# Token embedding, causal rotary attention, and a top-two mixture-of-experts feed-forward layer

A Trainium2 kernel in raw Bass, and a series of changes to it. Each change is traced through the code, then its result is given.

Sixteen sequences of 128 tokens are handled as eight pairs, in a software pipeline written as one unrolled loop per engine. Pool gathers embedding rows and computes inverse roots with `power`. The Tensor engine writes transposes and products to PSUM banks, the Scalar engine copies and exponentiates them, and the Vector engine normalises, adds residuals and routes tokens. In the loops `X_BANK`, bank 4, serves in turn the `xn` transposes, the `expert_transposes`, gate scores and place counts, the transposed attention output and the output projection, and counting semaphores such as `s_proj`, `s_res` and `s_place` hand it from one use to the next. After the loops, routed rows scattered to `x_rows` are processed by expert slots and returned through `y_rows`.

## The inputs

The reference program's inputs, by name, type and shape:

~~~text
x: int32 [16, 128]
mask_BS_i2_0: int32 [16, 128]
L0_tok_W_word: float32 [30522, 256]
L0_tok_W_pos: float32 [128, 256]
L0_tok_W_seg: float32 [3, 256]
L0_tok_gamma: float32 [256]
L0_tok_beta: float32 [256]
L0_attn_Wq: float32 [256, 256]
L0_attn_Wkv: float32 [128, 256]
L0_attn_Wproj: float32 [256, 256]
L0_ffn_W_gate: float32 [256, 8]
L0_ffn_b_gate: float32 [8]
L0_ffn_W1: float32 [8, 256, 256]
L0_ffn_b1: float32 [8, 256]
L0_ffn_W2: float32 [8, 256, 256]
L0_ffn_b2: float32 [8, 256]
~~~

## The kernel

This version passes the check below. Parts that the changes do not touch are left out, as marked.

~~~python
from contextlib import ExitStack
import numpy as np
import concourse.bass as bass
from concourse import mybir
ALU = mybir.AluOpType
ACT = mybir.ActivationFunctionType
F32 = mybir.dt.float32
F32R = mybir.dt.float32r
BF16 = mybir.dt.bfloat16
I32 = mybir.dt.int32
U32 = mybir.dt.uint32
AX_X = mybir.AxisListType.X
P = 128
SEQS = 16
PAIRS = SEQS // 2
D = 256
KC = D // P
HEADS, KVH, HD = 16, 4, 16
REP = HEADS // KVH
QK = (HEADS + KVH) * HD
QKV = QK + KVH * HD
EXPERTS, TOPK = 8, 2
TOKENS = SEQS * P
CAP = TOKENS + P
SLOTS = TOKENS * TOPK // P + EXPERTS - 1
SPARE = EXPERTS - 1
ROW = D + 2
NO_TOKEN = float(1 << 20)
LN_EPS, NORM_EPS, TOK_EPS = 1e-5, 1e-6, 1e-6
MASKED = -30000.0
PADV = 160
LN_STEPS, NORM_STEPS, ROPE_STEPS, STAGE_STEPS = 14, 6, 3, 4
ROUTE_STEPS, CHOSEN_STEPS, TABLE_STEPS = 9, 2, 12
XBUF, YBUF, CBUF, RBUF = 4, 4, 8, 2
C_ID, C_COS, C_SIN = 0, 128, 144
C_ECAP, C_EID = 160, 168
C_SLOT = 176
C_THR = C_SLOT + SLOTS
C_TRI = C_THR + SEQS
C_TOK = C_TRI + EXPERTS * EXPERTS
C_HALF = C_TOK + SEQS
C_WIDTH = C_HALF + 2
B_ID, B_BEFORE, B_ONES, B_MASK = 0, 128, 256, 384
B_WIDTH = 384 + REP * P
LOADED = 13
class SlotValues:
    def __init__(self, nc, table, engine, max_val):
        self.nc, self.table, self.engine, self.max_val, self.values = nc, table, engine, max_val, {}
# ... lines 49 to 56 left out
def attention_moe_program(nc, x_idx, seg_idx, w_word, w_pos, w_seg, gamma, beta, w_qkv, w_proj,
                          w_gate, b_gate, w1, b1, w2, b2, consts, consts_bf, out):
    x_rows = nc.dram_tensor("x_rows", (EXPERTS * CAP + SPARE * P, ROW), F32).ap()
    y_rows = nc.dram_tensor("y_rows", (TOPK * TOKENS, D), F32).ap()
    with ExitStack() as ctx:
        def sb(name, shape, dt=F32):
            return ctx.enter_context(nc.sbuf_tensor(name, shape, dt))
        def sem(name):
            return ctx.enter_context(nc.semaphore(name))
# ... lines 66 to 70 left out
        bg = sb("bg", [P, EXPERTS])
        widx = sb("widx", [P, SEQS], I32)
        sidx = sb("sidx", [P, SEQS], I32)
        h = sb("h", [P, SEQS, D])
        rows = sb("rows", [P, 2 * RBUF, ROW])
        raw = sb("raw", [P, KC, EXPERTS, D])
        wq_hi = sb("wq_hi", [P, KC, QKV], F32R)
# ... lines 78 to 102 left out
        kst = sb("kst", [P, 2, 2, KVH, 4 * HD], F32R)
        vz = sb("vz", [P, 2, 2, KVH * PADV])
        kpad = sb("kpad", [P, 2, KVH, P], F32R)
        qT = sb("qT", [P, 2, 2, REP * P], F32R)
# ... lines 107 to 123 left out
        dest = sb("dest", [P, SEQS, TOPK], I32)
        pad_rows = sb("pad_rows", [P, ROW])
        bn3 = sb("bn3", [P, 2, 6])
        mv3 = sb("mv3", [P, 2, 2])
        rstd3 = sb("rstd3", [P, 2])
        var3 = sb("var3", [P, 2])
        cnt = sb("cnt", [P, EXPERTS])
        over = sb("over", [P, EXPERTS, SEQS])
        tiles = sb("tiles", [P, EXPERTS])
        before_e = sb("before_e", [P, EXPERTS, EXPERTS])
        ends = sb("ends", [P, EXPERTS])
        slot_e = sb("slot_e", [P, SLOTS])
        slot_0 = sb("slot_0", [P, SLOTS])
        slot_r = sb("slot_r", [P, SLOTS])
        slot_row = sb("slot_row", [P, SLOTS], I32)
        slot_col = sb("slot_col", [P, SLOTS], I32)
        pad_row = sb("pad_row", [P, EXPERTS], I32)
        second = sb("second", [P, YBUF])
        to_row = sb("to_row", [P, YBUF], I32)
        ps = ctx.enter_context(nc.psum_tensor("ps", [P, 8, 512], F32))
        s_const = sem("s_const")
        s_widx, s_sidx = sem("s_widx"), sem("s_sidx")
        s_pos = [sem(f"s_pos{n}") for n in range(5)]
        s_word = [sem(f"s_word{t}") for t in range(SEQS)]
        s_emb = [sem(f"s_emb{t}") for t in range(SEQS)]
        s_wraw = sem("s_wraw")
        s_w1raw, s_w2raw = sem("s_w1raw"), sem("s_w2raw")
        s_hi, s_split_hi, s_split = sem("s_hi"), sem("s_split_hi"), sem("s_split")
        s_filled, s_half, s_seen0, s_nred, s_root = sem("s_filled"), sem("s_half"), sem("s_seen0"), sem("s_nred"), sem("s_root")
        s_qhi = sem("s_qhi")
        s_place, s_picked, s_rstd3 = sem("s_place"), sem("s_picked"), sem("s_rstd3")
        s_init = sem("s_init")
        s_ln = sem("s_ln")
        s_rstd = sem("s_rstd")
        s_xn = sem("s_xn")
        s_xTp, s_xThi, s_xTlo = sem("s_xTp"), sem("s_xThi"), sem("s_xTlo")
        s_qkv = sem("s_qkv")
        s_sq, s_rope, s_norm, s_v = sem("s_sq"), sem("s_rope"), sem("s_norm"), sem("s_v")
        s_stage = sem("s_stage")
        s_kTp, s_kT = sem("s_kTp"), sem("s_kT")
        s_qTp, s_qT = sem("s_qTp"), sem("s_qT")
        s_score, s_prob = sem("s_score"), sem("s_prob")
        s_pv, s_yd = sem("s_pv"), sem("s_yd")
        s_ydT, s_y = sem("s_ydT"), sem("s_y")
        s_yTp, s_yThi, s_yTlo = sem("s_yTp"), sem("s_yThi"), sem("s_yTlo")
        s_proj, s_res = sem("s_proj"), sem("s_res")
        s_ln3, s_x2 = sem("s_ln3"), sem("s_x2")
        s_x2Tp, s_x2T = sem("s_x2Tp"), sem("s_x2T")
        s_gate, s_route, s_chosen, s_before, s_dest = (sem("s_gate"), sem("s_route"), sem("s_chosen"),
# ... lines 173 to 187 left out
        def bc(ap, n, axis):
            ap = ap.unsqueeze(axis)
            shape = list(ap.shape)
            shape[axis] = n
            return ap.broadcast_to(shape)
        def part(t, *shape):
            flat = t.rearrange("p a c -> p (a c)") if len(t.shape) == 3 else t.rearrange("p b a c -> p (b a c)")
            return flat[:, 0:shape[0] * shape[1]].rearrange("p (m n) -> p m n", m=shape[0])
        past, past_n = part(qcos, SLOTS, EXPERTS), part(qsin, SLOTS, EXPERTS)
        slot_x, slot_y, hid = part(vz, XBUF, ROW), part(yd, YBUF, D), y
        prob_f = prob.rearrange("p a g n -> p (a g n)")
        b1_f, b2_f = prob_f[:, 0:EXPERTS * D], prob_f[:, EXPERTS * D:2 * EXPERTS * D]
        coming = raw.rearrange("p k e d -> p (k e d)").rearrange("p (c k d) -> p c k d", c=CBUF, k=TOPK)
        POS = [(0, 2), (2, 4), (4, 8), (8, 12), (12, SEQS)]
        def bank(n, cols=512):
            return ps[:, n, 0:cols]
        S_BANK, Q_BANK, X_BANK, V_BANK, QKV_BANK = 0, 2, 4, 5, 6
        qk_ps = ps[:, QKV_BANK:QKV_BANK + 2, 0:QK]
        v_ps = ps[:, QKV_BANK:QKV_BANK + 2, QK:QKV].rearrange("p a (g d) -> p a g d", d=HD)
        y_ps = ps[:, Q_BANK:Q_BANK + 2, :].rearrange("p a (s c) -> p a s c", c=2 * HD)
        vz_v = vz.rearrange("p b a (g c) -> p b a g c", c=PADV)
        qk_n = qsin.rearrange("p a n -> p (a n)")
        q_n = qk_n[:, 0:2 * HEADS * HD].rearrange("p (s d) -> p s d", d=HD)
        k_n = qk_n[:, 2 * HEADS * HD:].rearrange("p (s d) -> p s d", d=HD)
        def q_stage(b):
            v = qst[:, b].rearrange("p a s (c l d) -> p (a s) c l d", c=2, l=2)
            return v[:, :, :, 0], v[:, :, :, 1]
        raw_f = raw.rearrange("p k e d -> p (k e d)")
        w1_f = [w1_hi.rearrange("p k n -> p (k n)"), w1_lo.rearrange("p k n -> p (k n)")]
        w2_f = [w2_hi.rearrange("p k n -> p (k n)"), w2_lo.rearrange("p k n -> p (k n)")]
        PIECES = PAIRS // 2
        PIECE = KC * EXPERTS * D // PIECES
        ITERATIONS = range(-2, PAIRS + 2)
        def live(p):
            return 0 <= p < PAIRS
        def write_padding(eng, first, end):
            eng.wait_ge(s_padrow, 1)
            for e in range(first, end):
                at = eng.value_load(pad_row[0:1, e:e + 1], min_val=e * CAP, max_val=e * CAP + TOKENS)
                eng.dma_start(x_rows[bass.ds(at, P), :], pad_rows[:]).then_inc(s_pads, 16)
        block = ctx.enter_context(nc.Block())
        @block.sync
        def _(sp):
            sp.dma_start(widx[:], x_idx).then_inc(s_widx, 16)
            def positions(n):
                a, b = POS[n]
                sp.dma_start(h[:, a:b, :], bc(w_pos, b - a, 1)).then_inc(s_pos[n], 16)
            positions(0)
            sp.dma_start(sidx[:], seg_idx).then_inc(s_sidx, 16)
            sp.dma_start(raw_f[:, 0:KC * QKV].rearrange("p (k n) -> p k n", k=KC),
                         w_qkv.rearrange("(k p) n -> p k n", p=P)).then_inc(s_wraw, 16)
            positions(1)
            sp.dma_start(gam[:], gamma.partition_broadcast(P)).then_inc(s_const, 16)
            sp.dma_start(bet[:], beta.partition_broadcast(P)).then_inc(s_const, 16)
            sp.wait_ge(s_emb[1], 16)
            positions(2)
            sp.wait_ge(s_emb[3], 16)
            for n in range(3, len(POS)):
                positions(n)
            sp.wait_ge(s_hi, 4)
            for k in range(KC):
                sp.dma_start(raw[:, k], w1.rearrange("e (k p) d -> k p e d", p=P)[k]).then_inc(s_w1raw, 16)
            sp.wait_ge(s_split, 8)
            for k in range(KC):
                sp.dma_start(raw[:, k], w2.rearrange("e (k p) d -> k p e d", p=P)[k]).then_inc(s_w2raw, 16)
            sp.wait_ge(s_pv, 2 * PAIRS)
            sp.dma_start(b1_f, b1.rearrange("e d -> (e d)").partition_broadcast(P)).then_inc(s_bias, 16)
            sp.dma_start(b2_f, b2.rearrange("e d -> (e d)").partition_broadcast(P)).then_inc(s_bias, 16)
            write_padding(sp, 0, 4)
            sp.wait_ge(s_table, TABLE_STEPS)
            slot_at = SlotValues(nc, slot_row, mybir.EngineType.SP, EXPERTS * CAP + (SPARE - 1) * P)
            def load_slot(s, n):
                sp.dma_start(slot_x[:, n, :], x_rows[bass.ds(slot_at(s), P), :]).then_inc(s_slot[n], 16)
            slot_at(0)
            sp.wait_ge(s_pads, 16 * (EXPERTS + 1))
            for n in range(RBUF):
                sp.wait_ge(s_scat[n], 16 * 2 * TOPK * (PAIRS // RBUF))
            for s in range(XBUF):
                load_slot(s, s)
            for s in range(XBUF, SLOTS):
                sp.wait_ge(s_sxp, s - XBUF + 1)
                sp.wait_ge(s_to, s - XBUF + 1)
                load_slot(s, s % XBUF)
            for n in range(YBUF):
                sp.wait_ge(s_sent[n], 16 * len(range(n, SLOTS, YBUF)))
            back = y_rows.rearrange("(k t p) d -> t p k d", k=TOPK, p=P)
            for t in range(SEQS):
                n = t % CBUF
                if t >= CBUF:
                    sp.wait_ge(s_mix, 2 * (t - CBUF + 2 - t % 2))
                sp.dma_start(coming[:, n], back[t]).then_inc(s_back[n], 16)
        @block.gpsimd
        def _(pool):
            def gather(t, table, idx, done):
                nc.gpsimd.indirect_dma_start(
                    out=h[:, t, :], out_offset=None, in_=table,
                    in_offset=bass.IndirectOffsetOnAxis(ap=idx[:, t:t + 1], axis=0),
                    compute_op=ALU.add).then_inc(done, 16)
            def words(t):
                pool.wait_ge(s_pos[max(n for n, (a, b) in enumerate(POS) if a <= t)], 16)
                gather(t, w_word, widx, s_word[t])
            def segments(t):
                pool.wait_ge(s_word[t], 16)
                gather(t, w_seg, sidx, s_emb[t])
            pool.wait_ge(s_widx, 16)
            for t in range(2):
                words(t)
            nc.gpsimd.memset(half[:], -0.5).then_inc(s_half, 1)
            pool.wait_ge(s_sidx, 16)
            for t in range(2):
                segments(t)
            for t in range(2, 4):
                words(t)
            pool.wait_ge(s_half, 1)
            def power(out_ap, in_ap, done):
                nc.gpsimd.tensor_tensor(out_ap, in_ap, half[:, 0:2], ALU.pow).then_inc(done, 1)
            for i in ITERATIONS:
                if live(i - 2) and i <= PAIRS:
                    pool.wait_ge(s_ln3, 5 * (i - 1))
                    power(rstd3[:], var3[:], s_rstd3)
                if live(i + 2):
                    p = i + 2
                    pool.wait_ge(s_ln, LN_STEPS * p + 5)
                    power(rstd[:], var_e[:], s_rstd)
                for t in (2 * (i + 3), 2 * (i + 3) + 1):
                    if 4 <= t < SEQS:
                        words(t)
                if i == -2:
                    nc.gpsimd.memset(kpad[:].bitcast(F32), 0.0).then_inc(s_init, 1)
                if live(i + 1):
                    pool.wait_ge(s_rope, ROPE_STEPS * (i + 2))
                    nc.gpsimd.tensor_tensor(qcos[:], qcos[:], qsin[:], ALU.add).then_inc(s_add, 1)
                if live(i + 2):
                    pool.wait_ge(s_ln, LN_STEPS * p + 14)
                    power(rstd[:], var_e[:], s_rstd)
                for t in (2 * (i + 3), 2 * (i + 3) + 1):
                    if t < SEQS:
                        segments(t)
                if i == -2:
                    nc.gpsimd.memset(vz[:], 0.0).then_inc(s_filled, 1)
                    nc.gpsimd.memset(pad_rows[:, 0:D], 0.0).then_inc(s_filled, 1)
                    nc.gpsimd.memset(pad_rows[:, D:D + 1], NO_TOKEN).then_inc(s_filled, 1)
                    nc.gpsimd.memset(pad_rows[:, D + 1:ROW], 0.0).then_inc(s_filled, 1)
                    pool.wait_ge(s_filled, 4)
                    nc.gpsimd.memset(vz_v[:, :, :, :, HD:HD + 1], 1.0).then_inc(s_init, 1)
                if live(i + 1):
                    p = i + 1
                    q_hi, q_lo = q_stage(p % 2)
                    pool.wait_ge(s_qhi, p + 1)
                    nc.gpsimd.tensor_tensor(q_lo, bc(q_n, 2, 2), q_hi.bitcast(F32), ALU.subtract).then_inc(s_qlo, 1)
                if live(i - 2):
                    if i == PAIRS:
                        pool.wait_ge(s_ln3, 5 * PAIRS)
                        power(rstd3[:], var3[:], s_rstd3)
                    p = i - 2
                    pool.wait_ge(s_dest, p + 1)
                    for t in (2 * p, 2 * p + 1):
                        for k in range(TOPK):
                            nc.gpsimd.indirect_dma_start(
                                out=x_rows, out_offset=bass.IndirectOffsetOnAxis(ap=dest[:, t, k:k + 1], axis=0),
                                in_=rows[:, t % (2 * RBUF), :], in_offset=None).then_inc(s_scat[p % RBUF], 16)
            def send(s, n):
                nc.gpsimd.indirect_dma_start(
                    out=y_rows, out_offset=bass.IndirectOffsetOnAxis(ap=to_row[:, n:n + 1], axis=0),
                    in_=slot_y[:, n, :], in_offset=None, bounds_check=TOPK * TOKENS - 1,
                    oob_is_err=False).then_inc(s_sent[n], 16)
            for s in range(SLOTS):
                pool.wait_ge(s_ys, s + 1)
                pool.wait_ge(s_to, s + 1)
                send(s, s % YBUF)
        @block.tensor
        def _(pe):
            def split_product(out_ap, lhs, rhs, start=True, stop=True):
                n = len(lhs)
                for k in range(n):
                    (ah, al), (bh, bl) = lhs[k], rhs[k]
                    nc.tensor.matmul(out_ap, ah, bh, start=start and k == 0, stop=False)
                    nc.tensor.matmul(out_ap, ah, bl, start=False, stop=False)
                    last = nc.tensor.matmul(out_ap, al, bh, start=False, stop=stop and k == n - 1)
                return last
            def transpose_pair(n, src, done):
                for k in range(KC):
                    for a in range(2):
                        c = (2 * k + a) * P
                        last = nc.tensor.transpose(ps[:, n, c:c + P], src(a)[:, k * P:(k + 1) * P], ident)
                last.then_inc(done, 1)
            def q_transposes(p, a):
                for pr in range(2):
                    m = 4 * p + 2 * a + pr
                    if pr == 0:
                        pe.wait_ge(s_qlo, p + 1)
                    if m >= 2:
                        pe.wait_ge(s_qT, m - 1)
                    for j in range(REP):
                        two = qst[:, p % 2, a, 4 * j + 2 * pr:4 * j + 2 * pr + 2, :].rearrange("p s c -> p (s c)")
                        last = nc.tensor.transpose(ps[:, Q_BANK + pr, j * P:(j + 1) * P], two.bitcast(F32), ident)
                    last.then_inc(s_qTp, 1)
            def k_transposes(p):
                pe.wait_ge(s_stage, STAGE_STEPS * (p + 1))
                if p >= 1:
                    pe.wait_ge(s_yd, 2 * p)
                for a in range(2):
                    for pr in range(2):
                        c = (2 * a + pr) * P
                        keys = kst[:, p % 2, a, 2 * pr:2 * pr + 2, :].rearrange("p g c -> p (g c)").bitcast(F32)
                        last = nc.tensor.transpose(ps[:, V_BANK, c:c + P], keys, ident)
                last.then_inc(s_kTp, 1)
# ... lines 395 to 407 left out
            def values(p, a, groups):
                if groups[0] == 0 and a == 0:
                    pe.wait_ge(s_kT, 2 * (p + 1))
                    pe.wait_ge(s_v, p + 1)
                    pe.wait_ge(s_init, 2)
                if groups[0] == 0 and a == 1:
                    pe.wait_ge(s_yd, 2 * p + 1)
                for g in groups:
                    pe.wait_ge(s_prob, 8 * p + 4 * a + g + 1)
                    ins = nc.tensor.matmul(bank(V_BANK), vz[:, p % 2, a, g * P:(g + 1) * P], prob[:, a, g, :],
                                           start=(g == 0), stop=(g == KVH - 1))
                    if g == KVH - 1:
                        ins.then_inc(s_pv, 1)
            def gate(p, n):
                pe.wait_ge(s_x2T, p + 1)
                for a in range(2):
                    for k in range(KC):
                        last = nc.tensor.matmul(ps[:, n, EXPERTS * a:EXPERTS * (a + 1)], x2T[:, k, a, :],
                                                wg[:, k, :], start=(k == 0), stop=(k == KC - 1))
                last.then_inc(s_gate, 1)
            def before(p, n):
                pe.wait_ge(s_chosen, CHOSEN_STEPS * (p + 1))
                o = ps[:, n, 0:2 * EXPERTS]
                nc.tensor.matmul(o, cb[:, B_BEFORE:B_BEFORE + P], chosen.rearrange("p a e -> p (a e)"),
                                 start=True, stop=False)
                nc.tensor.matmul(o, cb[:, B_ONES:B_ONES + P], seen.rearrange("p a e -> p (a e)"),
                                 start=False, stop=True).then_inc(s_before, 1)
            def output_transposes(p):
                for a in range(2):
                    pe.wait_ge(s_yd, 2 * p + a + 1)
                    if a == 0:
                        pe.wait_ge(s_qT, 4 * p + 6 if live(p + 1) else 4 * p + 4)
                    for j in range(REP):
                        last = nc.tensor.transpose(ps[:, Q_BANK + a, j * P:(j + 1) * P],
                                                   yd[:, a, j * P:(j + 1) * P], ident)
                    last.then_inc(s_ydT, 1)
            pe.wait_ge(s_const, 16 * 6)
            def expert_transposes(p, n):
                pe.wait_ge(s_x2, 2 * (p + 1))
                transpose_pair(n, lambda a: rows[:, 2 * (p % RBUF) + a, 0:D], s_x2Tp)
            def normalised_transposes(p):
                pe.wait_ge(s_y, 2 * (p + 1))
                if p == PAIRS - 1:
                    pe.wait_ge(s_res, p)
                elif p >= 1:
                    pe.wait_ge(s_place, p)
                transpose_pair(X_BANK, lambda a: y[:, a, :], s_yTp)
            def projection(p):
                pe.wait_ge(s_yTlo, p + 1)
                pe.wait_ge(s_yThi, p + 1)
                for a in range(2):
                    last = split_product(ps[:, X_BANK, a * D:(a + 1) * D],
                                         [(yT_hi[:, k, a, :], yT_lo[:, k, a, :]) for k in range(KC)],
                                         [(wp_hi[:, k, :], wp_lo[:, k, :]) for k in range(KC)])
                    last.then_inc(s_proj, 1)
            for i in range(-2, PAIRS):
                if live(i):
                    k_transposes(i)
                if live(i - 2):
                    projection(i - 2)
                if live(i):
                    q_transposes(i, 0)
                if live(i + 1):
                    pe.wait_ge(s_xn, 2 * (i + 2))
                    if live(i - 2):
                        pe.wait_ge(s_res, i - 1)
                    transpose_pair(X_BANK, lambda a: xn[:, (i + 1) % 2, a, :], s_xTp)
                if live(i):
                    scores(i, 0, range(0, 2))
                if live(i - 1):
                    output_transposes(i - 1)
                if live(i + 1):
                    pe.wait_ge(s_xTlo, i + 2)
                    pe.wait_ge(s_xThi, i + 2)
                    if i == -1:
                        pe.wait_ge(s_hi, 4)
                    if live(i):
                        pe.wait_ge(s_v, i + 1)
# ... lines 486 to 497 left out
                    if i >= 1:
                        pe.wait_ge(s_y, 2 * i)
                    q_transposes(i, 1)
                    values(i, 0, range(2, KVH))
                if live(i - 2):
                    gate(i - 2, X_BANK)
                if live(i):
                    scores(i, 1, range(0, KVH))
                    values(i, 1, range(0, 2))
                if live(i - 2):
                    before(i - 2, X_BANK)
                if live(i):
                    values(i, 1, range(2, 3))
                if live(i - 1):
                    normalised_transposes(i - 1)
                if live(i):
                    values(i, 1, range(3, KVH))
            output_transposes(PAIRS - 1)
            projection(PAIRS - 2)
            normalised_transposes(PAIRS - 1)
            expert_transposes(PAIRS - 2, S_BANK)
            projection(PAIRS - 1)
            gate(PAIRS - 2, S_BANK)
            before(PAIRS - 2, S_BANK)
            expert_transposes(PAIRS - 1, S_BANK + 1)
            gate(PAIRS - 1, S_BANK + 1)
            before(PAIRS - 1, S_BANK + 1)
            nc.tensor.matmul(ps[:, X_BANK, 0:EXPERTS], cb[:, B_ONES:B_ONES + P], seen[:, 1, :],
                             start=True, stop=False)
            nc.tensor.matmul(ps[:, X_BANK, 0:EXPERTS], cb[:, B_ONES:B_ONES + P], chosen[:, 1, :],
                             start=False, stop=True).then_inc(s_before_all, 1)
            SX, SH, ST, SY = 0, 2, 4, 6
            def slot_transposes(s, b, n):
                pe.wait_ge(s_slot[n], (s // XBUF + 1) * 16)
                if s >= 2:
                    pe.wait_ge(s_sxhi, s - 1)
# ... lines 534 to 574 left out
        def _(act):
# ... lines 576 to 582 left out
            def copy(out_ap, in_ap, done):
                nc.scalar.activation(out_ap, in_ap, ACT.Copy).then_inc(done, 1)
            def x_bank(n=X_BANK):
                return ps[:, n, :].rearrange("p (k a t) -> p k a t", k=KC, a=2)
# ... lines 587 to 593 left out
            def probabilities(p, a, groups):
                for g in groups:
                    m = 8 * p + 4 * a + g
                    act.wait_ge(s_score, m + 1)
                    if p >= 1 and g == 0:
                        act.wait_ge(s_pv, 2 * (p - 1) + a + 1)
                    nc.scalar.activation(prob[:, a, g, :], bank(S_BANK + g % 2), ACT.Exp,
                                         scale=float(HD) ** -0.5).then_inc(s_prob, 1)
            def outputs(p, a):
                act.wait_ge(s_pv, 2 * p + a + 1)
                if p >= 1:
                    act.wait_ge(s_ydT, 2 * (p - 1) + a + 1)
                copy(yd[:, a, :], bank(V_BANK), s_yd)
            def attention_input(p):
                act.wait_ge(s_xTp, p + 1)
                if p >= 1:
                    act.wait_ge(s_qkv, 2 * p)
                    act.wait_ge(s_xTlo, p)
                copy(xT_hi[:], x_bank(), s_xThi)
# ... lines 613 to 622 left out
            def squares_and_values(p):
                act.wait_ge(s_qkv, 2 * (p + 1))
                if p >= 1:
                    act.wait_ge(s_nred, p)
                nc.scalar.activation(sq[:], qk_ps, ACT.Square).then_inc(s_sq, 1)
                if p >= 2:
# ... lines 629 to 632 left out
            def roots(p):
                act.wait_ge(s_norm, NORM_STEPS * p + 1)
                nc.scalar.activation(lnss[:], ss[:], ACT.Ln).then_inc(s_root, 1)
                act.wait_ge(s_root, 2 * p + 1)
                nc.scalar.activation(nrm[:], lnss[:], ACT.Exp, scale=0.5).then_inc(s_root, 1)
            def expert_input(p, n):
                act.wait_ge(s_x2Tp, p + 1)
                if p >= 1:
                    act.wait_ge(s_gate, p)
                copy(x2T[:], x_bank(n), s_x2T)
            def projection_input(p):
                act.wait_ge(s_yTp, p + 1)
                if p >= 1:
                    act.wait_ge(s_proj, 2 * p)
                    act.wait_ge(s_yTlo, p)
                copy(yT_hi[:], x_bank(), s_yThi)
            for i in range(-2, PAIRS):
# ... lines 650 to 657 left out
                    squares_and_values(i + 1)
                if live(i):
                    probabilities(i, 0, range(2, KVH))
                if live(i + 1):
                    roots(i + 1)
                if live(i - 2):
                    expert_input(i - 2, X_BANK)
                if live(i):
                    q_copies(i, 1)
                    outputs(i, 0)
                    probabilities(i, 1, range(0, KVH))
                if live(i + 1):
                    act.wait_ge(s_stage, STAGE_STEPS * (i + 1) + 2)
                    if i >= 1:
                        act.wait_ge(s_qTp, 4 * i)
                    copy(q_stage((i + 1) % 2)[0], bc(q_n, 2, 2), s_qhi)
                if i == 0:
                    act.wait_ge(s_filled, 4)
                    act.dma_start(x_rows[EXPERTS * CAP:, :].rearrange("(n p) c -> p n c", p=P),
                                  bc(pad_rows[:], SPARE, 1)).then_inc(s_pads, 16)
                if live(i):
                    parts, c = (w1_f, w2_f)[i // PIECES], i % PIECES
                    act.wait_ge((s_w1raw, s_w2raw)[i // PIECES], 16 * KC)
                    copy(parts[0][:, c * PIECE:(c + 1) * PIECE], raw_f[:, c * PIECE:(c + 1) * PIECE], s_split_hi)
                if live(i - 1):
                    projection_input(i - 1)
                if live(i):
                    outputs(i, 1)
            projection_input(PAIRS - 1)
            expert_input(PAIRS - 2, S_BANK)
            expert_input(PAIRS - 1, S_BANK + 1)
            write_padding(act, 4, EXPERTS)
            def slot_copy(dst, n, done):
                copy(dst, ps[:, n, 0:D].rearrange("p (k t) -> p k t", k=KC), done)
            for s in range(-2, SLOTS):
# ... lines 693 to 712 left out
        def _(dve):
            V = nc.vector
            def lo_part(dst, n, hi, done):
                V.tensor_tensor(dst, ps[:, n, :].rearrange("p (k a t) -> p k a t", k=KC, a=2), hi.bitcast(F32),
                                ALU.subtract).then_inc(done, 1)
            dve.wait_ge(s_wraw, 32)
            for n, (hi, lo, a, b) in enumerate(((wq_hi, wq_lo, 0, KC * QKV), (wp_hi, wp_lo, KC * QKV, KC * (QKV + D)))):
                V.tensor_copy(hi.rearrange("p k n -> p (k n)"), raw_f[:, a:b]).then_inc(s_hi, 1)
                dve.wait_ge(s_hi, 2 * n + 1)
                V.tensor_tensor(lo.rearrange("p k n -> p (k n)"), raw_f[:, a:b],
                                hi.rearrange("p k n -> p (k n)").bitcast(F32), ALU.subtract).then_inc(s_hi, 1)
            V.memset(seen[:], 0.0).then_inc(s_seen0, 1)
            def low_weights(parts, c, high):
                a, b = c * PIECE, (c + 1) * PIECE
                dve.wait_ge(s_split_hi, high)
                V.tensor_tensor(parts[1][:, a:b], raw_f[:, a:b], parts[0][:, a:b].bitcast(F32), ALU.subtract).then_inc(s_split, 2)
# ... lines 729 to 736 left out
            def embedding_norms(p, step):
                base = LN_STEPS * p
                pair = h[:, 2 * p:2 * p + 2, :]
                if step == 0:
                    for a in range(2):
                        dve.wait_ge(s_emb[2 * p + a], 16)
                    statistics(lambda a: pair[:, a, :], bn, mv, var_e, TOK_EPS, s_ln, base)
                if step == 1:
                    if p == 0:
                        dve.wait_ge(s_const, 16 * 6)
                    for a in range(2):
                        V.scalar_tensor_tensor(pair[:, a, :], pair[:, a, :], mv[:, a, 0:1], gam[:], ALU.subtract,
                                               ALU.mult).then_inc(s_ln, 1)
                if step in (2, 3):
                    a = step - 2
                    dve.wait_ge(s_rstd, 2 * p + 1)
                    dve.wait_ge(s_ln, base + 6 + a)
                    V.scalar_tensor_tensor(pair[:, a, :], pair[:, a, :], rstd[:, a:a + 1], bet[:], ALU.mult,
                                           ALU.add).then_inc(s_ln, 1)
                if step in (4, 5):
                    a = step - 4
                    dve.wait_ge(s_ln, base + 8 + a)
                    V.bn_stats(bn[:, a, :], pair[:, a, :]).then_inc(s_ln, 1)
                if step == 6:
                    for a in range(2):
                        dve.wait_ge(s_ln, base + 10 + a)
                        V.bn_aggr(mv[:, a, :], bn[:, a, :]).then_inc(s_ln, 1)
                    dve.wait_ge(s_ln, base + 13)
                    V.tensor_scalar(var_e[:], mv[:, :, 1], LN_EPS, None, ALU.add).then_inc(s_ln, 1)
                if step == 7:
                    dve.wait_ge(s_rstd, 2 * p + 2)
                    if p >= 2:
                        dve.wait_ge(s_xTp, p - 1)
                    for a in range(2):
                        V.tensor_scalar(xn[:, p % 2, a, :], pair[:, a, :], mv[:, a, 0:1], rstd[:, a:a + 1],
                                        ALU.subtract, ALU.mult).then_inc(s_xn, 1)
# ... lines 773 to 783 left out
            def squared_norms(p):
                dve.wait_ge(s_sq, p + 1)
                V.tensor_reduce(ss[:], sq.rearrange("p a (s d) -> p (a s) d", d=HD), AX_X, ALU.add).then_inc(s_nred, 1)
            def guard(p):
                dve.wait_ge(s_nred, p + 1)
                V.tensor_scalar(ss[:], ss[:], 1e-18, None, ALU.max).then_inc(s_norm, 1)
            def heron(p, step):
                dve.wait_ge(s_norm, NORM_STEPS * p + 1 + step)
                if step == 0:
                    dve.wait_ge(s_root, 2 * p + 2)
                    ins = V.reciprocal(inv[:], nrm[:])
                if step == 1:
# ... lines 796 to 821 left out
            def normalise_outputs(p):
                dve.wait_ge(s_ydT, 2 * (p + 1))
                V.reciprocal(rden.rearrange("p (a s) -> p a s", a=2), y_ps[:, :, :, HD]).then_inc(s_y, 1)
                dve.wait_ge(s_y, 2 * p + 1)
                if p >= 1:
                    dve.wait_ge(s_yTp, p)
                V.tensor_tensor(heads(y[:]), y_ps[:, :, :, 0:HD], bc(rden.rearrange("p (a s) -> p a s", a=2), HD, 3),
                                ALU.mult).then_inc(s_y, 1)
            def residual(p):
                dve.wait_ge(s_proj, 2 * (p + 1))
                x = h[:, 2 * p:2 * p + 2, :]
                V.tensor_tensor(x, x, ps[:, X_BANK, :].rearrange("p (a d) -> p a d", a=2), ALU.add).then_inc(s_res, 1)
                dve.wait_ge(s_res, p + 1)
                statistics(lambda a: h[:, 2 * p + a, :], bn3, mv3, var3, LN_EPS, s_ln3, 5 * p)
            def expert_input(p):
                dve.wait_ge(s_rstd3, p + 1)
                if p >= RBUF:
                    dve.wait_ge(s_scat[p % RBUF], 16 * 2 * TOPK * (p // RBUF))
                for a in range(2):
                    V.tensor_scalar(rows[:, 2 * (p % RBUF) + a, 0:D], h[:, 2 * p + a, :], mv3[:, a, 0:1], rstd3[:, a:a + 1],
                                    ALU.subtract, ALU.mult).then_inc(s_x2, 1)
            def route(p, n):
                base, r = ROUTE_STEPS * p, 2 * (p % RBUF)
                dve.wait_ge(s_gate, p + 1)
                V.tensor_tensor(sco[:], ps[:, n, 0:2 * EXPERTS].rearrange("p (a e) -> p a e", a=2),
                                bc(bg[:], 2, 1), ALU.add).then_inc(s_route, 1)
                dve.wait_ge(s_route, base + 1)
                for a in range(2):
                    V.max(top[:, 2 * p + a, :], sco[:, a, :]).then_inc(s_route, 1)
                for a in range(2):
                    dve.wait_ge(s_route, base + 2 + a)
                    V.max_index(topi[:, a, :], top[:, 2 * p + a, :], sco[:, a, :]).then_inc(s_route, 1)
                dve.wait_ge(s_route, base + 5)
                V.tensor_copy(topf[:], topi[:, :, 0:TOPK]).then_inc(s_route, 1)
                V.tensor_copy(rows[:, r:r + 2, D], cf[:, C_TOK + 2 * p:C_TOK + 2 * p + 2]).then_inc(s_route, 1)
                V.tensor_copy(rows[:, r:r + 2, D + 1], topi[:, :, 0]).then_inc(s_route, 1)
                dve.wait_ge(s_route, base + 6)
                ids = bc(bc(cf[:, C_EID:C_EID + EXPERTS], TOPK, 1), 2, 1)
                V.tensor_tensor(pick[:], ids, bc(topf[:], EXPERTS, 3), ALU.is_equal).then_inc(s_route, 1)
                cbase = CHOSEN_STEPS * p
                if p == 0:
                    dve.wait_ge(s_seen0, 1)
                else:
                    dve.wait_ge(s_before, p)
                    V.tensor_tensor(seen[:, 0, :], seen[:, 1, :], chosen[:, 1, :], ALU.add).then_inc(s_seen0, 1)
                    dve.wait_ge(s_seen0, p + 1)
                dve.wait_ge(s_route, base + 9)
                V.tensor_tensor(chosen[:], pick[:, :, 0, :], pick[:, :, 1, :], ALU.add).then_inc(s_chosen, 1)
                dve.wait_ge(s_chosen, cbase + 1)
                V.tensor_tensor(seen[:, 1, :], seen[:, 0, :], chosen[:, 0, :], ALU.add).then_inc(s_chosen, 1)
            def places(p, n):
                dve.wait_ge(s_before, p + 1)
                V.tensor_tensor(place[:], ps[:, n, 0:2 * EXPERTS].rearrange("p (a e) -> p a e", a=2),
                                bc(cf[:, C_ECAP:C_ECAP + EXPERTS], 2, 1), ALU.add).then_inc(s_place, 1)
                dve.wait_ge(s_place, p + 1)
                V.tensor_tensor(picked[:], pick[:], bc(place[:], TOPK, 2), ALU.mult).then_inc(s_picked, 1)
                dve.wait_ge(s_picked, 2 * p + 1)
                V.tensor_reduce(destf[:], picked[:], AX_X, ALU.add).then_inc(s_picked, 1)
                dve.wait_ge(s_picked, 2 * p + 2)
                V.tensor_copy(dest[:, 2 * p:2 * p + 2, :], destf[:]).then_inc(s_dest, 1)
            def projection_input(p):
                dve.wait_ge(s_yThi, p + 1)
                if p >= 1:
                    dve.wait_ge(s_proj, 2 * p)
                lo_part(yT_lo[:], X_BANK, yT_hi[:], s_yTlo)
            for i in range(-2, PAIRS):
                p = i + 1
                if live(i - 2):
                    residual(i - 2)
                if live(p):
                    dve.wait_ge(s_xThi, p + 1)
                    if p >= 1:
                        dve.wait_ge(s_qkv, 2 * p)
                    lo_part(xT_lo[:], X_BANK, xT_hi[:], s_xTlo)
                if live(i - 2):
                    expert_input(i - 2)
                if live(i + 2):
                    embedding_norms(i + 2, 0)
                if live(i - 1):
                    normalise_outputs(i - 1)
                if live(i + 2):
                    embedding_norms(i + 2, 1)
                if live(p):
                    squared_norms(p)
                    rotate(p)
                    guard(p)
                for step in range(5):
                    if live(p):
                        heron(p, step)
                    if live(i + 2):
                        embedding_norms(i + 2, step + 2)
                if live(p):
                    stage(p)
                if live(i + 2):
                    embedding_norms(i + 2, 7)
                if live(i - 2):
                    route(i - 2, X_BANK)
                    places(i - 2, X_BANK)
                if live(i - 1):
                    projection_input(i - 1)
                if live(i):
                    low_weights((w1_f, w2_f)[i // PIECES], i % PIECES, i + 1)
            normalise_outputs(PAIRS - 1)
            residual(PAIRS - 2)
            expert_input(PAIRS - 2)
            projection_input(PAIRS - 1)
            residual(PAIRS - 1)
            route(PAIRS - 2, S_BANK)
            places(PAIRS - 2, S_BANK)
            expert_input(PAIRS - 1)
            route(PAIRS - 1, S_BANK + 1)
            places(PAIRS - 1, S_BANK + 1)
            steps = [0]
            def table(ins):
                ins.then_inc(s_table, 1)
                steps[0] += 1
                dve.wait_ge(s_table, steps[0])
            slots = cf[:, C_SLOT:C_SLOT + SLOTS]
            dve.wait_ge(s_before_all, 1)
            V.tensor_copy(cnt[:], ps[:, X_BANK, 0:EXPERTS]).then_inc(s_cnt, 1)
            dve.wait_ge(s_cnt, 1)
# ... lines 943 to 957 left out
            def slot_lo(dst, n, hi, done):
                V.tensor_tensor(dst, ps[:, n, 0:D].rearrange("p (k t) -> p k t", k=KC), hi.bitcast(F32),
                                ALU.subtract).then_inc(done, 1)
# ... lines 961 to 1005 left out
def constants():
# ... lines 1007 to 1010 left out
    cf[:, C_COS:C_COS + HD] = np.tile(np.cos(angle), 2)
# ... lines 1012 to 1022 left out
    cb[:, B_MASK:] = np.tile(np.where(np.arange(P)[:, None] > np.arange(P), MASKED, 0.0), REP)
    return cf, cb.astype(mybir.dt.np(BF16))
def kernel(**inputs):
# ... lines 1026 to 1032 left out
    arrays = {
        "x_idx": a["x"].T, "seg_idx": a["mask_BS_i2_0"].T, "w_word": a["L0_tok_W_word"], "w_pos": a["L0_tok_W_pos"],
        "w_seg": a["L0_tok_W_seg"], "gamma": a["L0_tok_gamma"], "beta": a["L0_tok_beta"], "w_qkv": w_qkv,
        "w_proj": w_proj, "w_gate": a["L0_ffn_W_gate"], "b_gate": a["L0_ffn_b_gate"], "w1": a["L0_ffn_W1"],
# ... lines 1037 to 1040 left out
    args = [nc.dram_tensor(k, v.shape, mybir.dt.from_np(v.dtype), kind="ExternalInput").ap() for k, v in arrays.items()]
    out = nc.dram_tensor("out", (SEQS, P, D), F32, kind="ExternalOutput").ap()
# ... lines 1043 to 1046 left out
~~~

## The check

Each version is built for the chip and then run in the instruction-level simulator with its race detector on. The run must end, and the outputs must be finite and agree with the reference within bounds. A version can fail by a data race (a PSUM bank conflict among them), a semaphore race, a deadlock, NaN or inf, wrong values, a read of memory that it has not written, or a refusal by the build. The simulator fills memory that was never written with NaN and refuses most reads of bytes that still belong to an earlier tile.

## Change 1, to the kernel above

~~~diff
--- before.py
+++ after.py
@@ -142,7 +142,7 @@
         to_row = sb("to_row", [P, YBUF], I32)
         ps = ctx.enter_context(nc.psum_tensor("ps", [P, 8, 512], F32))
         s_const = sem("s_const")
-        s_widx, s_sidx = sem("s_widx"), sem("s_sidx")
+        s_idx = sem("s_idx")
         s_pos = [sem(f"s_pos{n}") for n in range(5)]
         s_word = [sem(f"s_word{t}") for t in range(SEQS)]
         s_emb = [sem(f"s_emb{t}") for t in range(SEQS)]
@@ -228,21 +228,18 @@
         block = ctx.enter_context(nc.Block())
         @block.sync
         def _(sp):
-            sp.dma_start(widx[:], x_idx).then_inc(s_widx, 16)
+            sp.dma_start(widx[:], x_idx).then_inc(s_idx, 16)
             def positions(n):
                 a, b = POS[n]
                 sp.dma_start(h[:, a:b, :], bc(w_pos, b - a, 1)).then_inc(s_pos[n], 16)
             positions(0)
-            sp.dma_start(sidx[:], seg_idx).then_inc(s_sidx, 16)
+            sp.dma_start(sidx[:], seg_idx).then_inc(s_idx, 16)
             sp.dma_start(raw_f[:, 0:KC * QKV].rearrange("p (k n) -> p k n", k=KC),
                          w_qkv.rearrange("(k p) n -> p k n", p=P)).then_inc(s_wraw, 16)
             positions(1)
             sp.dma_start(gam[:], gamma.partition_broadcast(P)).then_inc(s_const, 16)
             sp.dma_start(bet[:], beta.partition_broadcast(P)).then_inc(s_const, 16)
-            sp.wait_ge(s_emb[1], 16)
-            positions(2)
-            sp.wait_ge(s_emb[3], 16)
-            for n in range(3, len(POS)):
+            for n in range(2, len(POS)):
                 positions(n)
             sp.wait_ge(s_hi, 4)
             for k in range(KC):
@@ -289,11 +286,10 @@
             def segments(t):
                 pool.wait_ge(s_word[t], 16)
                 gather(t, w_seg, sidx, s_emb[t])
-            pool.wait_ge(s_widx, 16)
+            pool.wait_ge(s_idx, 32)
             for t in range(2):
                 words(t)
             nc.gpsimd.memset(half[:], -0.5).then_inc(s_half, 1)
-            pool.wait_ge(s_sidx, 16)
             for t in range(2):
                 segments(t)
             for t in range(2, 4):
@@ -302,7 +298,7 @@
             def power(out_ap, in_ap, done):
                 nc.gpsimd.tensor_tensor(out_ap, in_ap, half[:, 0:2], ALU.pow).then_inc(done, 1)
             for i in ITERATIONS:
-                if live(i - 2) and i <= PAIRS:
+                if live(i - 2):
                     pool.wait_ge(s_ln3, 5 * (i - 1))
                     power(rstd3[:], var3[:], s_rstd3)
                 if live(i + 2):
@@ -336,9 +332,6 @@
                     pool.wait_ge(s_qhi, p + 1)
                     nc.gpsimd.tensor_tensor(q_lo, bc(q_n, 2, 2), q_hi.bitcast(F32), ALU.subtract).then_inc(s_qlo, 1)
                 if live(i - 2):
-                    if i == PAIRS:
-                        pool.wait_ge(s_ln3, 5 * PAIRS)
-                        power(rstd3[:], var3[:], s_rstd3)
                     p = i - 2
                     pool.wait_ge(s_dest, p + 1)
                     for t in (2 * p, 2 * p + 1):
@@ -463,9 +456,6 @@
             for i in range(-2, PAIRS):
                 if live(i):
                     k_transposes(i)
-                if live(i - 2):
-                    projection(i - 2)
-                if live(i):
                     q_transposes(i, 0)
                 if live(i + 1):
                     pe.wait_ge(s_xn, 2 * (i + 2))
@@ -512,8 +502,9 @@
                     normalised_transposes(i - 1)
                 if live(i):
                     values(i, 1, range(3, KVH))
+                if live(i - 1):
+                    projection(i - 1)
             output_transposes(PAIRS - 1)
-            projection(PAIRS - 2)
             normalised_transposes(PAIRS - 1)
             expert_transposes(PAIRS - 2, S_BANK)
             projection(PAIRS - 1)
@@ -887,14 +878,12 @@
             for i in range(-2, PAIRS):
                 p = i + 1
                 if live(i - 2):
-                    residual(i - 2)
+                    expert_input(i - 2)
                 if live(p):
                     dve.wait_ge(s_xThi, p + 1)
                     if p >= 1:
                         dve.wait_ge(s_qkv, 2 * p)
                     lo_part(xT_lo[:], X_BANK, xT_hi[:], s_xTlo)
-                if live(i - 2):
-                    expert_input(i - 2)
                 if live(i + 2):
                     embedding_norms(i + 2, 0)
                 if live(i - 1):
@@ -917,12 +906,12 @@
                 if live(i - 2):
                     route(i - 2, X_BANK)
                     places(i - 2, X_BANK)
+                if live(i):
+                    low_weights((w1_f, w2_f)[i // PIECES], i % PIECES, i + 1)
                 if live(i - 1):
                     projection_input(i - 1)
-                if live(i):
-                    low_weights((w1_f, w2_f)[i // PIECES], i % PIECES, i + 1)
+                    residual(i - 1)
             normalise_outputs(PAIRS - 1)
-            residual(PAIRS - 2)
             expert_input(PAIRS - 2)
             projection_input(PAIRS - 1)
             residual(PAIRS - 1)
~~~

The change merges `s_widx` and `s_sidx` into `s_idx`, drops two `s_emb` waits, moves `projection` and `residual` to the end of the preceding iteration, and leaves one `rstd3` `power` call in each of Pool iterations 2 to 9. Two things are to be checked: whether each `X_BANK` projection is read by `residual` before the bank is rewritten, and whether the last `power` can complete before `expert_input(PAIRS - 1)` needs it.

`projection(i - 1)` now ends Tensor iteration `i`, behind the waits for `s_yTlo` and `s_yThi` at `i`, so both readers of the transposed `y` have left bank 4. `residual(i - 1)` ends Vector iteration `i`, waits for `s_proj` at `2 * i`, reads the bank and raises `s_res` to `i`. The next write of bank 4, the `xn` transposes of iteration `i + 1`, waits for `s_res` at that `i`. Iteration 7 has no `xn` transposes; `expert_transposes(5)` waits for `s_x2` at 12, which follows `residual(5)` through `s_ln3` and `s_rstd3`. In the tail, `normalised_transposes(7)` waits for `s_res` at 7.

The last `power` opens Pool iteration 9 with `s_ln3` at 40. Pool arrives there after `s_dest` at 7, from `places(6)`. Both `residual(7)`, which supplies the 40, and `places(6)` stand before `expert_input(7)` in the Vector tail, so `s_rstd3` reaches 8.

`s_idx` holds 32 only when both index loads have landed, and the early position loads write `h[:, 4:16]`, apart from the first two pairs.

Verdict: it passes the check.

Result: the version passed the check.

## Change 2, on top of change 1

~~~diff
--- before.py
+++ after.py
@@ -884,6 +884,8 @@
                     if p >= 1:
                         dve.wait_ge(s_qkv, 2 * p)
                     lo_part(xT_lo[:], X_BANK, xT_hi[:], s_xTlo)
+                if live(i - 2):
+                    expert_input(i - 2)
                 if live(i + 2):
                     embedding_norms(i + 2, 0)
                 if live(i - 1):
@@ -906,12 +908,12 @@
                 if live(i - 2):
                     route(i - 2, X_BANK)
                     places(i - 2, X_BANK)
-                if live(i):
-                    low_weights((w1_f, w2_f)[i // PIECES], i % PIECES, i + 1)
                 if live(i - 1):
                     projection_input(i - 1)
-                    residual(i - 1)
+                if live(i):
+                    low_weights((w1_f, w2_f)[i // PIECES], i % PIECES, i + 1)
             normalise_outputs(PAIRS - 1)
+            residual(PAIRS - 2)
             expert_input(PAIRS - 2)
             projection_input(PAIRS - 1)
             residual(PAIRS - 1)
~~~

The change adds an `expert_input(i - 2)` call after the `xT_lo` step, takes `residual(i - 1)` out of the Vector loop, moves `low_weights` after `projection_input`, and puts `residual(PAIRS - 2)` in the tail. Two things are to be checked: whether `s_x2` reaches `2 * (p + 1)` only once pair `p` is in `rows`, and whether each `s_rstd3` wait follows that pair's `residual`.

Each call of `expert_input(p)` raises `s_x2` twice, and the loop now calls it twice per iteration, before and after `lo_part`. Pair 0 alone would bring `s_x2` to 4, the count `expert_transposes(1)` awaits, so that wait would no longer show that pair 1 is in `rows`. This is a fault, but it takes effect only once an `expert_input` executes.

`expert_input(0)` opens Vector iteration 2 with `dve.wait_ge(s_rstd3, p + 1)`, a wait for 1. That count comes from Pool's `power(rstd3[:], var3[:], s_rstd3)`, and Pool iteration 2 first executes `pool.wait_ge(s_ln3, 5 * (i - 1))`, a wait for 5. `s_ln3` is raised through the `statistics` call in `residual`. In the version it starts from, `residual(0)` closed iteration 1; now only the tail calls `residual`, for pairs 6 and 7.

So `s_ln3` is 0 at iteration 2. The Vector engine waits for Pool's `power`, Pool waits for `s_ln3`, and the first `residual` lies behind the loop that the Vector engine cannot leave. The circle is closed and the kernel deadlocks.

Verdict: it deadlocks.

Result: the version deadlocked.

~~~text
DeadlockException: Deadlock detected!
simulate(): machine quiescent with 17 timeline(s) still parked — deadlock:
  Core 0: DVE waits for PL, PL waits for DVE.
  Core 0: DVE is stuck at I-5379 (TensorScalarPtr, kernel.py:832): s_rstd3 (Sem153) is 0 and must be >= 1. PL I-627 (TensorTensor, kernel.py:299) would add 1, but PL is stuck at it; 7 more instructions would add to it.
  Core 0: PL is stuck at I-627 (TensorTensor, kernel.py:299): s_ln3 (Sem182) is 0 and must be >= 5. DVE I-5956 (BNStats, kernel.py:722) would add 1, but comes 359 instructions after I-5379, where DVE is stuck; 9 more instructi
~~~

## Change 3, on top of change 1

~~~diff
--- before.py
+++ after.py
@@ -149,7 +149,7 @@
         s_wraw = sem("s_wraw")
         s_w1raw, s_w2raw = sem("s_w1raw"), sem("s_w2raw")
         s_hi, s_split_hi, s_split = sem("s_hi"), sem("s_split_hi"), sem("s_split")
-        s_filled, s_half, s_seen0, s_nred, s_root = sem("s_filled"), sem("s_half"), sem("s_seen0"), sem("s_nred"), sem("s_root")
+        s_half, s_seen0, s_nred, s_root = sem("s_half"), sem("s_seen0"), sem("s_nred"), sem("s_root")
         s_qhi = sem("s_qhi")
         s_place, s_picked, s_rstd3 = sem("s_place"), sem("s_picked"), sem("s_rstd3")
         s_init = sem("s_init")
@@ -320,11 +320,11 @@
                     if t < SEQS:
                         segments(t)
                 if i == -2:
-                    nc.gpsimd.memset(vz[:], 0.0).then_inc(s_filled, 1)
-                    nc.gpsimd.memset(pad_rows[:, 0:D], 0.0).then_inc(s_filled, 1)
-                    nc.gpsimd.memset(pad_rows[:, D:D + 1], NO_TOKEN).then_inc(s_filled, 1)
-                    nc.gpsimd.memset(pad_rows[:, D + 1:ROW], 0.0).then_inc(s_filled, 1)
-                    pool.wait_ge(s_filled, 4)
+                    nc.gpsimd.memset(vz[:], 0.0).then_inc(s_half, 1)
+                    nc.gpsimd.memset(pad_rows[:, 0:D], 0.0).then_inc(s_half, 1)
+                    nc.gpsimd.memset(pad_rows[:, D:D + 1], NO_TOKEN).then_inc(s_half, 1)
+                    nc.gpsimd.memset(pad_rows[:, D + 1:ROW], 0.0).then_inc(s_half, 1)
+                    pool.wait_ge(s_half, 5)
                     nc.gpsimd.memset(vz_v[:, :, :, :, HD:HD + 1], 1.0).then_inc(s_init, 1)
                 if live(i + 1):
                     p = i + 1
@@ -663,7 +663,7 @@
                         act.wait_ge(s_qTp, 4 * i)
                     copy(q_stage((i + 1) % 2)[0], bc(q_n, 2, 2), s_qhi)
                 if i == 0:
-                    act.wait_ge(s_filled, 4)
+                    act.wait_ge(s_half, 5)
                     act.dma_start(x_rows[EXPERTS * CAP:, :].rearrange("(n p) c -> p n c", p=P),
                                   bc(pad_rows[:], SPARE, 1)).then_inc(s_pads, 16)
                 if live(i):
~~~

The change removes the semaphore `s_filled` and counts its four memsets on `s_half`, so that the Pool and Scalar waits for them become `s_half` at 5. Two things are to be checked: whether `s_half` at 5 implies that `vz` and all of `pad_rows` are written, and whether `s_half` at 1 still implies that `half` is written before `power` reads it.

Five memsets now increment `s_half` by one each: `half`, `vz`, and the three pieces of `pad_rows`, which cover columns 0 to 255, 256 and 257 of its 258. The last four stand under `if i == -2`, so they run once. Five increments in all mean that 5 is reached only when every one of the five has completed. Pool's `pool.wait_ge(s_half, 5)` therefore places the 1.0 memset of `vz_v` after the zeroing of `vz`, and the Scalar engine's wait for 5 places its DMA from `pad_rows` after all three pieces. Pool keeps its own wait, so the order does not rest on Pool's program order, which the Trainium skill's GPSIMD Engine Reference says is no barrier between its cores.

The count of 1 is awaited by `pool.wait_ge(s_half, 1)`, which precedes `for i in ITERATIONS`. The four added increments come from instructions behind that wait on the same engine, so none can have been counted when it is tested. The only source of the 1 is the memset of `half`. Every `power` call is inside the loop, behind that wait, and reads a finished `half`.

Verdict: it passes the check.

Result: the version passed the check.

## Change 4, on top of change 1

~~~diff
--- before.py
+++ after.py
@@ -332,6 +332,9 @@
                     pool.wait_ge(s_qhi, p + 1)
                     nc.gpsimd.tensor_tensor(q_lo, bc(q_n, 2, 2), q_hi.bitcast(F32), ALU.subtract).then_inc(s_qlo, 1)
                 if live(i - 2):
+                    if i == PAIRS:
+                        pool.wait_ge(s_ln3, 5 * PAIRS)
+                        power(rstd3[:], var3[:], s_rstd3)
                     p = i - 2
                     pool.wait_ge(s_dest, p + 1)
                     for t in (2 * p, 2 * p + 1):
~~~

The change adds, in Pool iteration `PAIRS`, a wait for `s_ln3` at `5 * PAIRS` and a `power` call into `rstd3` ahead of the `s_dest` wait. Two things are to be checked: whether `s_ln3` can reach `5 * PAIRS` before Pool issues the scatters of pair `PAIRS - 2`, and whether every Pool write of `rstd3` is ordered against the reads in `expert_input(PAIRS - 1)`.

`s_ln3` reaches 40 through `residual(7)` in the Vector tail. Ahead of it stand `expert_input(6)`, which needs `s_rstd3` at 7 and `s_scat[0]` at 192, and `projection_input(7)`. The 7 comes from the `power` at the top of Pool iteration 8, and the 192 from the scatters of pairs 0, 2 and 4. None of this needs the scatters of pair 6, so the added wait is met and the added `power` brings `s_rstd3` to 8.

Pool then passes `s_dest` at 7 and scatters pair 6. Iteration 9 still satisfies `if live(i - 2):`, so it waits for `s_ln3` at 40, already reached, and calls `power` on `rstd3` a ninth time. `expert_input(7)` waits for `s_rstd3` at 8, which the added call has supplied, and reads `rstd3[:, a:a + 1]`.

The ninth write follows only `residual(7)` and `places(6)`, and both precede `expert_input(7)` on the Vector engine. No semaphore orders that write after those reads, so it is a data race on `rstd3`. `var3` is unchanged, so the stored values are identical; the check's ordering rule is broken all the same.

Verdict: it fails with a data race.

Result: the version failed with a data race.

~~~text
RaceCondition: Single-core race (core 0)
WRITE(rstd3) without proper synchronization with prior op READ(rstd3) which is DVE instruction #459, but this WRITE is only synchronized with DVE instructions through #458.
Prior Instruction I-6060 : DVE TensorScalarPtr wait:S[s_scat1]>=192 out=[dt.float32@rows_set+516:[[1032, 128], [1, 256]]] in=[dt.float32@h_set+3584:[[4096, 128], [1, 256]], dt.float32@mv3_set:[[4, 128], [1, 1]], dt.float32@rstd3_set:[[2, 128], [1, 1]]] op0=AluOpType.subtract reverse0=False op1=AluOpType.mult reverse1=False apply_transpose=False is_tensor_scalar_addr=False is_scalar_tensor_tensor=False is_tensor_tensor_scan=False negate_second_output=False  update:S[s_x2]++1
[cut]
~~~

## Change 5, on top of change 1

~~~diff
--- before.py
+++ after.py
@@ -456,6 +456,9 @@
             for i in range(-2, PAIRS):
                 if live(i):
                     k_transposes(i)
+                if live(i - 2):
+                    projection(i - 2)
+                if live(i):
                     q_transposes(i, 0)
                 if live(i + 1):
                     pe.wait_ge(s_xn, 2 * (i + 2))
@@ -502,9 +505,8 @@
                     normalised_transposes(i - 1)
                 if live(i):
                     values(i, 1, range(3, KVH))
-                if live(i - 1):
-                    projection(i - 1)
             output_transposes(PAIRS - 1)
+            projection(PAIRS - 2)
             normalised_transposes(PAIRS - 1)
             expert_transposes(PAIRS - 2, S_BANK)
             projection(PAIRS - 1)
~~~

The change moves `projection` on the Tensor engine from the end of an iteration to after `k_transposes` of the next, with `projection(PAIRS - 2)` after the loop. Two things are to be checked: whether every wait ahead of `projection` can be met while the Vector engine stands in `residual(i - 1)`, and whether `X_BANK` keeps each projection until `residual` has read it.

While the Vector engine stands in `residual(i - 1)` it awaits `s_proj` at `2 * i`, from `projection(i - 1)` in Tensor iteration `i + 1`. Ahead of that is `k_transposes(i + 1)`, which waits for `s_stage` at `4 * (i + 2)` and `s_yd` at `2 * (i + 1)`. `stage(i + 1)` is called earlier in Vector iteration `i`. The `s_yd` count ends with the Scalar engine's `outputs(i, 1)`, which needs `s_pv` at `2 * i + 2` and `s_ydT` at `2 * i`, both from Tensor iteration `i`. `projection` itself waits for `s_yTlo` and `s_yThi` at `i`; the Vector part was issued just before `residual(i - 1)`, and the Scalar part precedes `outputs(i, 1)`. After the loop, `output_transposes(7)` needs `s_yd` at 15 and 16 and `s_qT` at 32, not the Vector tail.

Between `normalised_transposes(i - 1)` and `projection(i - 1)` the Tensor engine writes banks other than 4. After the projection, the `xn` transposes wait for `s_res` at `i`, the count `residual(i - 1)` raises. In iteration 7, `expert_transposes(5)` waits for `s_x2` at 12, behind `residual(5)`. `normalised_transposes(7)` waits for `s_res` at 7.

Verdict: it passes the check.

Result: the version passed the check.

## Change 6, to the kernel above

~~~diff
--- before.py
+++ after.py
@@ -293,7 +293,6 @@
             for t in range(2):
                 words(t)
             nc.gpsimd.memset(half[:], -0.5).then_inc(s_half, 1)
-            pool.wait_ge(s_sidx, 16)
             for t in range(2):
                 segments(t)
             for t in range(2, 4):
@@ -302,7 +301,7 @@
             def power(out_ap, in_ap, done):
                 nc.gpsimd.tensor_tensor(out_ap, in_ap, half[:, 0:2], ALU.pow).then_inc(done, 1)
             for i in ITERATIONS:
-                if live(i - 2) and i <= PAIRS:
+                if live(i - 2):
                     pool.wait_ge(s_ln3, 5 * (i - 1))
                     power(rstd3[:], var3[:], s_rstd3)
                 if live(i + 2):
~~~

The change removes Pool's wait on `s_sidx` before the first `segments` calls and drops the `i <= PAIRS` condition on the `power` call at the top of the Pool loop. Two things are to be checked: whether `sidx` has landed before any `segments` gather reads it, and whether every Pool write of `rstd3` is ordered against the reads in `expert_input(PAIRS - 1)`.

The SP queue issues `widx`, `positions(0)` and `sidx` as three DMAs, with `s_widx`, `s_pos[0]` and `s_sidx` for their completions. Pool still waits for `s_widx` at 16, and `words(0)` for `s_pos[0]` at 16. `segments(0)` then waits only for `s_word[0]`, which its own word gather raises, and reads `sidx[:, 0:1]` as its row index. With `pool.wait_ge(s_sidx, 16)` gone, no wait on that path covers the `sidx` load. Its place on the SP queue gives no help: `sidx` is issued behind `widx` and `positions(0)`, the only SP DMAs that Pool has waited for, so their completion says nothing about it. The gather can read indices that have not landed and add the wrong row of `w_seg` into `h`, a data race on `sidx`.

The other edit carries a second fault. Iteration `PAIRS` keeps its own `power` for pair 7, bringing `s_rstd3` to 8, and iteration 9 now writes `rstd3` again. That ninth write waits for `s_ln3` at 40, after `s_dest` at 7, and both counts come before `expert_input(7)`, which may still be reading. The `sidx` race is met first, because `segments(0)` runs before the Pool loop begins.

Verdict: it fails with a data race.

Result: the version failed with a data race.

~~~text
RaceCondition: Single-core race (core 0)
READ(sidx) without proper synchronization with prior op WRITE(sidx) that updates s_sidx to 16, but this READ only waited on s_sidx >= 0. The prior op is SDMA packets on HWDGE queue of SP (qSPDynamicHW) engines 0,1,2,3,4,5,6,7,8,9,10,11,12,13,14,15 (#2 on engine 0).
Prior Instruction I-54 :  SP DMACopy out=[dt.int32@sidx_set:[[16, 128], [1, 16]]] in=[dt.int32@seg_idx_set:[[16, 128], [1, 16]]] queue=qSPDynamicHW mode=Copy oob_is_err=True cce_op=AluOpType.bypass single_packet=False ant_dge_precooked=True  update:S[s_sidx]+=16
[cut]
~~~

## Change 7, to the kernel above

~~~diff
--- before.py
+++ after.py
@@ -893,8 +893,6 @@
                     if p >= 1:
                         dve.wait_ge(s_qkv, 2 * p)
                     lo_part(xT_lo[:], X_BANK, xT_hi[:], s_xTlo)
-                if live(i - 2):
-                    expert_input(i - 2)
                 if live(i + 2):
                     embedding_norms(i + 2, 0)
                 if live(i - 1):
@@ -917,12 +915,12 @@
                 if live(i - 2):
                     route(i - 2, X_BANK)
                     places(i - 2, X_BANK)
+                if live(i):
+                    low_weights((w1_f, w2_f)[i // PIECES], i % PIECES, i + 1)
                 if live(i - 1):
                     projection_input(i - 1)
-                if live(i):
-                    low_weights((w1_f, w2_f)[i // PIECES], i % PIECES, i + 1)
+                    residual(i - 1)
             normalise_outputs(PAIRS - 1)
-            residual(PAIRS - 2)
             expert_input(PAIRS - 2)
             projection_input(PAIRS - 1)
             residual(PAIRS - 1)
~~~

The change removes `expert_input(i - 2)` from the Vector loop, puts `low_weights` before `projection_input`, adds `residual(i - 1)` at the loop's end, and removes `residual(PAIRS - 2)` from the tail. Two things are to be checked: whether each pair's projection is added to `h` exactly once, and whether `s_x2` reaches the count each `expert_transposes` awaits without depending on a later `route`.

The Vector loop keeps `residual(i - 2)` at its top and gains `residual(i - 1)` at its end. Pair 0 is therefore handled at the end of iteration 1 and again at the top of iteration 2, and likewise for every pair up to 5. The first call waits for `s_proj` at 2, adds bank 4 into `h` and raises `s_res` to 1. On the Tensor engine, iteration 2 has issued `projection(0)` and then waits for `s_res` at `i - 1`, which is 1. That is now met, so the four `xn` transposes of pair 3 go into bank 4. The second `residual(0)` waits again for `s_proj` at 2, long since true, and reads the same bank with nothing ordering it against those transposes. The Trainium skill's PSUM page says such an overlap on one bank and quadrant raises a collision and mostly returns wrong data. Here the check stops.

`s_x2` is a second fault. The Vector engine's `expert_input` now runs only in the tail, while `route(0, X_BANK)` in iteration 2 needs `s_gate`, and that chain starts at `s_x2` at 2. The bank conflict comes first, at that iteration's top.

Verdict: it fails with a data race.

Result: the version failed with a data race.

~~~text
PsumBankConflict: PSUM bank conflict (core 0): DVE READ(ps) and the earlier PE WRITE(ps) both use PSUM bank 4, partitions 0-31, and nothing orders them: the earlier instruction is PE instruction #176 and engine DVE is only synchronized with PE instructions through #164. Two engines may not access one 2048-byte PSUM bank within the same 32-partition quadrant at the same time, reads included and whether or not their bytes overlap (here partitions 0-127 on PE and 0-127 on DVE): the bank is one single-ported RAM per partition and the hardware does not arbitrate. On trn2 the NEFF runs to completion and NRT reports TRAINIUM_NC_ERROR_TYPE_PSUM_COLLISION (NRT_EXEC_COMPLETED_WITH_ERR, code 1004), a colliding read can return corrupted data and a colliding Activation or DVE write is mostly dropped; measured for every pairing of a PE write, an Activation read or write and a DVE read or write in one block, clean across quadrants and across banks. Order the two with a semaphore wait, or put them on different banks. (neuron-cc's scheduler fences such pairs, in a pass concourse does not run; Tile serializes the accesses to each PSUM bank.)
[cut]
~~~
